# A change to a kernel

A Trainium2 kernel in Tile for eight cores. Each change is traced through the code before it is run; then its result is given, and at the end why.

## The inputs

From the reference program:

~~~python
kernel_name = 'mk_adaln_d1_jaxref_r8_4765b1'
~~~

The reference program's inputs, by name, type and shape, before any split over the cores:

~~~text
L0_attn_hidden_states: bfloat16 [8, 256, 256]
L0_attn_Wq: bfloat16 [256, 32, 64]
L0_attn_bq: bfloat16 [32, 64]
L0_attn_Wk: bfloat16 [256, 8, 64]
L0_attn_bk: bfloat16 [8, 64]
L0_attn_Wv: bfloat16 [256, 8, 64]
L0_attn_bv: bfloat16 [8, 64]
L0_attn_Wo: bfloat16 [32, 64, 256]
L0_attn_bo: bfloat16 [256]
L0_attn_sinks: bfloat16 [32]
L0_ffn_gate_w: bfloat16 [256, 64]
L0_ffn_bias: bfloat16 [64]
L0_ffn_w_gate: bfloat16 [64, 256, 96]
L0_ffn_w_up: bfloat16 [64, 256, 96]
L0_ffn_w_down: bfloat16 [64, 96, 256]
L0_ffn_ws_gate: bfloat16 [256, 96]
L0_ffn_ws_up: bfloat16 [256, 96]
L0_ffn_ws_down: bfloat16 [96, 256]
L0_c: bfloat16 [8, 256]
L0_wmod: bfloat16 [256, 1536]
~~~

## The kernel

This version passes the check below. Parts that the changes do not touch are left out, as marked.

~~~python
import numpy as np
import ml_dtypes
from concourse import mybir
import concourse.bass as bass
A = mybir.AluOpType
F = mybir.ActivationFunctionType
X = mybir.AxisListType
bf = mybir.dt.bfloat16
f32 = mybir.dt.float32
f32r = mybir.dt.float32r
f16 = mybir.dt.float16
ALL = ("core_a", "core_b", "hbm")
G8 = [list(range(8))]
def input_shard_spec():
    return {
        "L0_attn_hidden_states": (ALL, None, None),
        "L0_c": (ALL, None),
        "L0_ffn_w_gate": (ALL, None, None),
        "L0_ffn_w_up": (ALL, None, None),
        "L0_ffn_w_down": (ALL, None, None),
    }
def _consts():
    half = 32
    inv = (1.0 / np.float32(150000.0) ** (np.arange(half, dtype=np.float32) * np.float32(2.0) / np.float32(64))).astype(np.float32)
    t = np.arange(256, dtype=np.float32)
    fr = (t[:, None] * inv[None, :]).astype(np.float32)
    cos = np.tile(np.cos(fr).T.astype(np.float32), (4, 1))
    sin = np.tile(np.sin(fr).T.astype(np.float32), (4, 1))
    rope = np.concatenate([cos, sin], 1).astype(np.float32)
    idf = np.eye(128, dtype=np.float32)
    tri = (np.arange(128)[:, None] < np.arange(128)[None, :]).astype(np.float32)
    iota = np.repeat(np.arange(48, dtype=np.float32), 8)[None, :].repeat(128, 0)
    cb = np.concatenate([tri, np.ones((128, 128), np.float32), idf, iota], 1).astype(ml_dtypes.bfloat16)
    rep = np.zeros((64, 24, 128), np.float32)
    slot = np.arange(384)
    for r in range(8):
        for k in range(3):
            rep[8 * r + slot[128 * k:128 * k + 128] // 48, 3 * r + k, np.arange(128)] = 1
    rep = rep.reshape(64, -1).astype(ml_dtypes.bfloat16)
    srow = (slot % 48).reshape(3, 128).T.astype(np.float32)
    m = np.zeros((8, 8), np.float32)
    for r in range(8):
        m[r, :r] = 1.0 / 128
    msk = np.tile(m.reshape(1, 64), (128, 1))
    emask = np.zeros((128, 384), np.float32)
    emask[0:8] = np.tile(np.eye(8, dtype=np.float32), (1, 48))
    cf = np.concatenate([idf, srow, -srow, msk], 1).astype(np.float32)
    cb = np.concatenate([cb.astype(np.float32), emask], 1).astype(ml_dtypes.bfloat16)
    return rope, cb, rep, cf
def kernel(tc, ins, outs):
    nc = tc.nc
    out = outs[0]
    ins = {k: v[tuple(slice(None) for _ in v.shape)] for k, v in ins.items()}
    rope_n, cb_n, rep_n, cf_n = _consts()
    rope_d = nc.inline_tensor(rope_n, name="c_rope")
    cb_d = nc.inline_tensor(cb_n, name="c_bf")
    rep_d = nc.inline_tensor(rep_n, name="c_rep")
    cf_d = nc.inline_tensor(cf_n, name="c_f")
    V, S, P, T = nc.vector, nc.scalar, nc.gpsimd, nc.tensor
    with tc.sbuf_pool(name="w", bufs=1) as wp, tc.sbuf_pool(name="act", bufs=1) as ap:
        def load(name, shape, src, dt=bf, eng=None):
            t = wp.tile(shape, dt, name=name)
            (eng or nc.sync).dma_start(out=t[:], in_=src)
            return t
        wmod = ins["L0_wmod"].rearrange("(k p) n -> p k n", p=128)
        cT = load("cT", [128, 2], ins["L0_c"][0].rearrange("(k p) -> p k", p=128), eng=nc.scalar)
        xs = load("xs", [128, 2, 256], ins["L0_attn_hidden_states"][0].rearrange("(t p) m -> p t m", p=128))
        brow = wp.tile([1, 3584], bf, name="brow")
        bqv = ins["L0_attn_bq"].rearrange("(b j t) d -> b t j d", b=2, j=4)
        wm = wp.tile([128, 2, 1536], bf, name="wm")
        nc.sync.dma_start(out=wm[:, :, 0:512], in_=wmod[:, :, 0:512])
        cf = load("cf", [128, 198], cf_d[:, :], f32)
        for b in range(2):
            nc.gpsimd.dma_start(out=brow[:, 1024 * b:1024 * b + 1024].rearrange("o (t j d) -> o t j d", t=4, j=4), in_=bqv[b].unsqueeze(0))
        nc.gpsimd.dma_start(out=brow[:, 2048:2560], in_=ins["L0_attn_bk"].rearrange("h d -> (h d)").unsqueeze(0))
        wk = load("wk", [128, 2, 512], ins["L0_attn_Wk"].rearrange("(k p) h d -> p k (h d)", p=128))
        rope = load("rope", [128, 2, 256], rope_d[:, :].rearrange("p (a t) -> p a t", a=2), f32)
        wq = wp.tile([128, 2, 2, 4, 256], bf, name="wq")
        wqs = ins["L0_attn_Wq"].rearrange("(k p) (b j t) d -> p k b t j d", p=128, b=2, j=4)
        def loadq(b, t):
            for k in range(2):
                nc.sync.dma_start(out=wq[:, k, b, t].rearrange("p (j d) -> p j d", j=4), in_=wqs[:, k, b, t])
        loadq(0, 0)
        wv = load("wv", [128, 2, 512], ins["L0_attn_Wv"].rearrange("(k p) h d -> p k (h d)", p=128))
        nc.sync.dma_start(out=brow[:, 2560:3072], in_=ins["L0_attn_bv"].rearrange("h d -> (h d)").unsqueeze(0))
        loadq(0, 1)
        sink = load("sink", [128, 32], ins["L0_attn_sinks"].unsqueeze(0).to_broadcast([128, 32]))
        loadq(0, 2)
        for i in range(2):
            nc.sync.dma_start(out=brow[:, 3072 + 256 * i:3328 + 256 * i], in_=ins["L0_attn_bo"].unsqueeze(0))
        loadq(0, 3)
        for t in range(4):
            loadq(1, t)
        wo = load("wo", [128, 16, 256], ins["L0_attn_Wo"].rearrange("(c a) d m -> (a d) c m", a=2))
        nc.sync.dma_start(out=wm[:, :, 512:1536], in_=wmod[:, :, 512:1536])
        cb = load("cb", [128, 1152], cb_d[:, :])
        gw = load("gw", [128, 2, 64], ins["L0_ffn_gate_w"].rearrange("(k p) e -> p k e", p=128))
        ebias = load("ebias", [128, 64], ins["L0_ffn_bias"].unsqueeze(0).to_broadcast([128, 64]))
        wsg = load("wsg", [128, 2, 96], ins["L0_ffn_ws_gate"].rearrange("(k p) f -> p k f", p=128))
        wsu = load("wsu", [128, 2, 96], ins["L0_ffn_ws_up"].rearrange("(k p) f -> p k f", p=128))
        wsd = load("wsd", [96, 256], ins["L0_ffn_ws_down"][:, :])
        rep = load("rep", [64, 24, 128], rep_d[:, :].rearrange("e (k r) -> e k r", k=24))
        weg = load("weg", [128, 8, 2, 96], ins["L0_ffn_w_gate"].rearrange("e (k p) f -> p e k f", p=128))
        weu = load("weu", [128, 8, 2, 96], ins["L0_ffn_w_up"].rearrange("e (k p) f -> p e k f", p=128))
        wed = load("wed", [96, 8, 256], ins["L0_ffn_w_down"].rearrange("e f m -> f e m"))
        idf = cf[:, 0:128]
        srow = cf[:, 128:131]
        nsrow = cf[:, 131:134]
        tri = cb[:, 0:128]
        ones_b = cb[:, 128:256]
        idb = cb[:, 256:384]
        iota48 = cb[:, 384:768].rearrange("p (s e) -> p s e", e=8)
        emask = cb[0:8, 768:1152].rearrange("p (s e) -> p s e", e=8)
        h2all = ap.tile([128, 8, 512], bf, name="h2all")
        posall = ap.tile([128, 8, 24], bf, name="posall")
        totall = ap.tile([128, 8, 64], bf, name="totall")
        wall = ap.tile([128, 8, 16], bf, name="wall")
        yall = [ap.tile([128, 8, 256], bf, name="yall%d" % i) for i in range(3)]
        outall = [ap.tile([128, 8, 256], bf, name="outall%d" % i) for i in range(2)]
        pid = nc.gpsimd.partition_id()
        with tc.collective(
            replica_groups=G8,
            shared_outs=[h2all[:], posall[:], totall[:], wall[:]] + [y[:] for y in yall] + [o[:] for o in outall],
            sems=8,
        ) as cc:
            with tc.psum_pool(name="psA", bufs=1) as ps, tc.sbuf_pool(name="actA", bufs=1) as apa:
                attn_and_x1(nc, tc, ap, apa, ps, ins, dict(
                    cT=cT, xs=xs, cf=cf, wm=wm, brow=brow, wk=wk, rope=rope, wq=wq, wv=wv, sink=sink, wo=wo, idf=idf,
                    idb=idb, ones_b=ones_b, pid=pid, gw=gw, ebias=ebias), out_d := {})
            with tc.psum_pool(name="psB", bufs=1) as ps, tc.sbuf_pool(name="actB", bufs=1, reuse_waits="tile") as apb:
                moe(nc, tc, apb, ps, cc, out, dict(
                    out_d, idf=idf, idb=idb, tri=tri, cb=cb, ones_b=ones_b, iota48=iota48, emask=emask, srow=srow, nsrow=nsrow, xs=xs,
                    wsg=wsg, wsu=wsu, wsd=wsd, rep=rep, weg=weg, weu=weu, wed=wed, h2all=h2all,
                    posall=posall, totall=totall, wall=wall, yall=yall, outall=outall))
def attn_and_x1(nc, tc, gp, ap, ps, ins, c, res):
    with tc.manual_schedule(engines={mybir.EngineType.PE, mybir.EngineType.Activation, mybir.EngineType.DVE, mybir.EngineType.Pool}):
        _attn(nc, tc, gp, ap, ps, ins, c, res)
def _attn(nc, tc, gp, ap, ps, ins, c, res):
    V, S, P, T = nc.vector, nc.scalar, nc.gpsimd, nc.tensor
    idf = c["idf"]
    def pj(name, shape=(128, 512), dt=f32):
        return ps.tile(list(shape), dt, tag="pj", bufs=2, name=name)
    mhalf = gp.tile([128, 2], f32, name="mhalf")
    mrow = gp.tile([128, 8], f32, name="mrow")
    mmat = gp.tile([128, 8, 128], bf, name="mmat")
    hidz = gp.tile([96, 10, 128], bf, name="hidz")
    off = gp.tile([128, 8, 8], f32, name="off")
    onec = gp.tile([128, 1], f32, name="onec")
    gwf = gp.tile([128, 2, 64], f32, name="gwf")
    ebias2 = gp.tile([128, 64], f32, name="ebias2")
    modc2 = gp.tile([128, 4], f32, name="modc2")
    P.memset(mhalf[:], -0.5)
    one1 = ap.tile([1, 256], bf, name="one1")
    V.memset(one1[:], 1.0)
    wrm = ap.tile([128, 512], bf, name="wrm")
    V.memset(wrm[:], 0.0)
    wrs = ap.tile([128, 1], f32, name="wrs")
    V.memset(wrs[:], 0.0)
    S.activation(wrs[:], wrs[:], F.Exp)
    pw0 = ps.tile([128, 512], f32, tag="av", bufs=1, name="pw0")
    def warm(k, n=512):
        for _ in range(k):
            T.matmul(pw0[:, 0:n], wrm[:, 0:128], wrm[:, 0:n], start=True, stop=True)
    warm(8)
    vaug = ap.tile([128, 2, 8, 66], f16, name="vaug")
    P.memset(vaug[:, :, :, 64:66], 1.0)
    xs = c["xs"]
    st = ap.tile([128, 2, 6], f32, name="st")
    mv = ap.tile([128, 2, 2], f32, name="mv")
    ve = ap.tile([128, 2], f32, name="ve")
    rs = ap.tile([128, 2], f32, name="rs")
    xn = ap.tile([128, 2, 256], f32, name="xn")
    th = ap.tile([128, 2], f32, name="th")
    S.activation(th[:], c["cT"][:], F.Tanh, scale=0.5)
    sil = ap.tile([128, 2], f32, name="sil")
    silh = ap.tile([128, 2, 2], f16, name="silh")
    V.bn_stats(st[:, 0], xs[:, 0])
    V.scalar_tensor_tensor(sil[:], th[:], 1.0, c["cT"][:], A.add, A.mult)
    V.tensor_scalar(silh[:, :, 0], sil[:], 0.5, None, A.mult)
    V.scalar_tensor_tensor(silh[:, :, 1], sil[:], 0.5, silh[:, :, 0], A.mult, A.subtract)
    V.bn_stats(st[:, 1], xs[:, 1])
    for t in range(2):
        V.bn_aggr(mv[:, t], st[:, t])
# ... lines 184 to 192 left out
    modc = ap.tile([128, 4], f32, name="modc")
# ... lines 194 to 196 left out
    pb = ps.tile([128, 512], f32, tag="acc", bufs=1, name="pb")
# ... lines 198 to 202 left out
    bcol = ap.tile([128, 20], f32, name="bcol")
    for t in range(2):
        V.tensor_scalar(xn[:, t], xs[:, t], mv[:, t, 0:1], rs[:, t:t + 1], A.subtract, A.mult)
    hF = ap.tile([128, 2, 256], f32, name="hF")
    hh = ap.tile([128, 2, 256], f16, name="hh")
    hl = ap.tile([128, 2, 256], f16, name="hl")
# ... lines 209 to 218 left out
    sexp = ap.tile([128, 32], f32, name="sexp")
# ... lines 220 to 222 left out
    dall = ap.tile([128, 2, 2, 4, 4], f32, name="dall")
    rall = ap.tile([128, 2, 2, 4, 4], f32, name="rall")
    o = ap.tile([128, 2, 2, 4, 4, 64], f16, name="o")
    oT = ap.tile([128, 16, 256], f16, name="oT")
    idh = ap.tile([128, 128], f16, name="idh")
    row4 = gp.tile([128, 4, 256], f32, name="row4")
# ... lines 229 to 233 left out
    krh = [ap.tile([128, 2, 256], f16, tag="krh", bufs=2, name="krh") for _ in range(2)]
    krl = [ap.tile([128, 2, 256], f16, tag="krl", bufs=2, name="krl") for _ in range(2)]
    qrh = [ap.tile([128, 2, 256], f16, tag="qrh", bufs=8, name="qrh") for _ in range(8)]
    qrl = [ap.tile([128, 2, 256], f16, tag="qrl", bufs=8, name="qrl") for _ in range(8)]
    def proj(src):
        pq = pj("pq")
        for w in range(2):
            for k in range(2):
                for i, hx in enumerate((hh, hl)):
                    T.matmul(pq[:, w * 256:(w + 1) * 256], src(k)[:, w::2], hx[:, k], start=k == 0 and i == 0, stop=k == 1 and i == 1)
        return pq
    def rope_a(pq, bi):
        t1 = ap.tile([128, 2, 256], f32, tag="t1", bufs=3, name="t1")
        t2 = ap.tile([128, 2, 256], f32, tag="t2", bufs=3, name="t2")
        ev, od = pq[:, 0:256], pq[:, 256:512]
        be, bo_ = bcol[:, bi:bi + 1], bcol[:, bi + 1:bi + 2]
        V.scalar_tensor_tensor(t1[:, 0], ev, be, cos, A.add, A.mult)
        V.scalar_tensor_tensor(t2[:, 1], od, bo_, sin, A.add, A.mult)
        return t1, t2
    def rope_b(pq, bi, t1, t2):
        ev, od = pq[:, 0:256], pq[:, 256:512]
        be, bo_ = bcol[:, bi:bi + 1], bcol[:, bi + 1:bi + 2]
        V.scalar_tensor_tensor(t1[:, 1], od, bo_, cos, A.add, A.mult)
        V.scalar_tensor_tensor(t2[:, 0], ev, be, sin, A.add, A.mult)
    def rope_g(qf, t1, t2, w):
        P.tensor_tensor(qf[:, w], t1[:, w], t2[:, 1 - w], A.subtract if w == 0 else A.add)
    def split(qf, h, l):
        S.activation(h[:], qf[:], F.Copy)
        V.tensor_tensor(l[:], qf[:], h[:], A.subtract)
    def newqf():
        return ap.tile([128, 2, 256], f32, tag="qf", bufs=3, name="qf")
    def qsrc(i):
        return lambda k: c["wq"][:, k, i // 4, i % 4]
    def ksrc(b):
        return lambda k: c["wk"][:, k, 256 * b:256 * b + 256]
    def rest(pq, bi, key):
        qfs[key] = newqf()
        t1, t2 = rope_a(pq, bi)
        rope_b(pq, bi, t1, t2)
        rope_g(qfs[key], t1, t2, 0)
        rope_g(qfs[key], t1, t2, 1)
    def vproj(tt):
        pv = pj("pv")
        for k in range(2):
            T.matmul(pv[:], hh[:, k, tt * 128:(tt + 1) * 128], c["wv"][:, k], start=k == 0, stop=False)
        T.matmul(pv[:], one1[:, 0:128], brow[:, 2560:3072], start=False, stop=True)
        S.activation(vaug[:, tt, :, 0:64], pv[:].rearrange("p (g d) -> p g d", g=8), F.Copy)
    def scores(i, mid=()):
        ss = [ps.tile([128, 2, 512], f32, tag="s", bufs=2, name="s") for _ in range(2)]
# ... lines 283 to 292 left out
        for s in ss:
            p = ap.tile([128, 2, 2, 256], bf, tag="p", bufs=6, name="p")
# ... lines 295 to 301 left out
    def mask(p):
        P.affine_select(p[:, :, 0, 128:256], p[:, :, 0, 128:256], pattern=[[0, 2], [-1, 128]], compare_op=A.is_ge, fill=0.0, base=0, channel_multiplier=1)
        P.affine_select(p[:, :, 1, 0:128], p[:, :, 1, 0:128], pattern=[[0, 2], [1, 128]], compare_op=A.is_ge, fill=0.0, base=0, channel_multiplier=-1)
    def av_mm(n, p):
        b, half = n // 8, n % 2
        if half == 0:
            av = ps.tile([128, 2, 2, 65], f32, tag="av", bufs=1, name="av")
        else:
            av = pj("av1", (128, 2, 2, 65))
        for jj in range(2):
            g = 4 * b + 2 * half + jj
            for qt in range(2):
                for kt in range(2):
                    T.matmul(av[:, qt, jj, :], p[:, jj, kt, qt * 128:(qt + 1) * 128], vaug[:, kt, g, 0:65], start=kt == 0, stop=kt == 1)
        return av
    def norm(n, av):
        b, t, half = n // 8, (n // 2) % 4, n % 2
        jl = slice(2 * half, 2 * half + 2)
        V.tensor_tensor(dall[:, :, b, jl, t], av[:, :, :, 64], sv[:, b, jl, t].unsqueeze(1).to_broadcast([128, 2, 2]), A.add)
        V.reciprocal(rall[:, :, b, jl, t], dall[:, :, b, jl, t])
        V.tensor_tensor(o[:, :, b, jl, t, :], av[:, :, :, 0:64], rall[:, :, b, jl, t].unsqueeze(3).to_broadcast([128, 2, 2, 64]), A.mult)
    def trans(m, js=(0, 1, 2, 3)):
        b, t = m // 2, 2 * (m % 2)
        po = pj("po", [128, len(js), 2, 128], f16)
        for j in js:
            for qt in range(2):
                T.transpose(po[:, j - js[0], qt], o[:, qt, b, j, t:t + 2, :].rearrange("p a d -> p (a d)"), idh[:])
        c0 = 8 * b + t // 2 + 2 * js[0]
        S.activation(oT[:, c0:c0 + 2 * len(js) - 1:2, :], po[:].rearrange("p a q k -> p a (q k)"), F.Copy)
    def wo_mm(m, js=(0, 1, 2, 3)):
        b, t = m // 2, 2 * (m % 2)
        for j in js:
            ch = 8 * b + 2 * j + t // 2
            for qt in range(2):
                T.matmul(acc[:, qt * 256:(qt + 1) * 256], oT[:, ch, qt * 128:(qt + 1) * 128], c["wo"][:, ch], start=False, stop=m == 3 and j == 3, skip_group_check=True)
    def modrow(hb):
        pr = pj("pr")
        n = 0
        for k in range(2):
            for hl_ in range(2):
                T.matmul(pr[:], silb[:, k, hl_], c["wm"][:, k, 512 + hb * 512:1024 + hb * 512], start=n == 0, stop=n == 3)
                n += 1
        S.activation(row4[:, 2 * hb:2 * hb + 2], pr[:].rearrange("p (a m) -> p a m", a=2), F.Copy)
# ... lines 345 to 347 left out
    def copyh(j):
        S.activation(dst[j][0][:], qfs[j][:], F.Copy)
    def subl(j):
        V.tensor_tensor(dst[j][1][:], qfs[j][:], dst[j][0][:], A.subtract)
# ... lines 352 to 372 left out
    silb = ap.tile([128, 2, 2, 128], f16, name="silb")
    sg = ap.tile([128, 2, 256], f32, name="sg")
    gmax = ap.tile([128, 2, 256], f32, name="gmax")
    g2 = row4[:, 0:4:3]
    def prj(j):
        pq = proj(ksrc(1) if j == "k" else qsrc(j))
        rest(pq, 18 if j == "k" else 2 * j, j)
    PROJ = {0: [2], 1: [3, 4], 2: [5, "k"], 3: [6], 4: [7]}
    MID = {0: [1], 1: [2], 2: [3], 3: ["k"]}
    END = {2: [4], 3: [5], 4: [6], 5: [7]}
    SUB = {0: [1], 1: [2], 2: [3], 3: ["k"]}
    pend = {}
    for i in range(8):
# ... lines 386 to 394 left out
        if i == 1:
            acc = ps.tile([128, 512], f32, tag="acc", bufs=1, name="acc")
# ... lines 397 to 420 left out
        if i == 5:
# ... lines 422 to 435 left out
            V.tensor_copy(modc2[:, 0:2], pm2[:, 0:2])
            V.tensor_scalar(modc2[:, 2:4], pm2[:, 2:4], 1.0, None, A.add)
    wtile = ps.tile([128, 512], f32, tag="s", bufs=2, name="wtile")
    def warm2(n):
        for _ in range(n):
            T.matmul(wtile[:], idh[:], c["wo"][:, 0:2].rearrange("p a b -> p (a b)"), start=True, stop=True)
    warm2(3)
    av = av_mm(14, pend[7][0])
# ... lines 444 to 455 left out
    x1 = gp.tile([128, 2, 256], f32, name="x1")
    ga = row4[:, 0]
    st = ap.tile([128, 2, 6], f32, name="st2")
    mv = gp.tile([128, 2, 2], f32, name="mv2")
    ve = ap.tile([128, 2], f32, name="ve2")
    rs = gp.tile([128, 2], f32, name="rs2")
    def x1m(t):
        V.tensor_tensor(x1[:, t], acc[:, t * 256:(t + 1) * 256], ga, A.mult)
    def x1a(t):
        V.tensor_tensor(x1[:, t], x1[:, t], xs[:, t], A.add)
    def aggr(t):
        V.bn_aggr(mv[:, t], st[:, t])
    def vep(t):
        V.tensor_scalar(ve[:, t:t + 1], mv[:, t, 1:2], 1e-5, None, A.add)
        P.tensor_tensor(rs[:, t:t + 1], ve[:, t:t + 1], mhalf[:, 0:1], A.pow)
    x1m(0)
# ... lines 472 to 482 left out
    res["row4"] = row4
    res.update(mhalf=mhalf, mmat=mmat, hidz=hidz, off=off, onec=onec, gwf=gwf, ebias2=ebias2, modc2=modc2, acc=acc)
def moe(nc, tc, ap, ps, cc, out, c):
    with tc.manual_schedule(engines={mybir.EngineType.PE, mybir.EngineType.Activation, mybir.EngineType.DVE}):
        _moe(nc, tc, ap, ps, cc, out, c)
def _moe(nc, tc, ap, ps, cc, out, c):
    V, S, P, T = nc.vector, nc.scalar, nc.gpsimd, nc.tensor
    row4, idf, idb, xs, acc = c["row4"], c["idf"], c["idb"], c["xs"], c["acc"]
    sem_h, sem_p, sem_w, sem_y0, sem_y1, sem_y2, sem_o0, sem_o1 = cc.sems
    sem_y = (sem_y0, sem_y1, sem_y2)
    def bank(tag, shape, dt=f32, bufs=1, name="bk"):
        return ps.tile(shape, dt, tag=tag, bufs=bufs, name=name)
    x1 = c["x1"]
    mv, rs = c["mv"], c["rs"]
    wt = bank("px1", [128, 384], name="wt")
    def warm(n):
        for _ in range(n):
            T.matmul(wt[:], c["ones_b"], c["cb"][:, 384:768], start=True, stop=True)
    xn = ap.tile([128, 2, 256], f32, name="xn2")
    h2 = ap.tile([128, 2, 256], f32, name="h2")
    h2b = ap.tile([128, 2, 256], bf, name="h2b")
    h2T = ap.tile([128, 2, 256], f32, name="h2T")
    h2Tb = ap.tile([128, 2, 256], bf, name="h2Tb")
    for t in range(2):
        V.tensor_scalar(xn[:, t], x1[:, t], mv[:, t, 0:1], rs[:, t:t + 1], A.subtract, A.mult)
        P.tensor_tensor(h2[:, t], xn[:, t], row4[:, 2], A.mult)
        P.tensor_tensor(h2b[:, t], h2[:, t], row4[:, 1], A.add)
    modc2 = c["modc2"]
    for t in range(2):
        pt = bank("a", [128, 2, 128], bufs=2, name="pt2")
        for mh in range(2):
            T.transpose(pt[:, mh], xn[:, t, mh * 128:(mh + 1) * 128], idf)
        S.activation(h2T[:, 0, t * 128:(t + 1) * 128], pt[:, 0], F.Identity, bias=modc2[:, 0:1], scale=modc2[:, 2:3])
        V.tensor_scalar(h2T[:, 1, t * 128:(t + 1) * 128], pt[:, 1], modc2[:, 3:4], modc2[:, 1:2], A.mult, A.add)
    warm(2)
    cc.remote_dma_broadcast_einops(c["h2all"][:], h2b[:].rearrange("p t m -> p (t m)"), remote_sem=sem_h, repeat="R p f -> S p R f")
    P.tensor_copy(h2Tb[:], h2T[:])
    pl = bank("b", [128, 2, 64], bufs=2, name="pl")
    for t in range(2):
        for k in range(2):
            T.matmul(pl[:, t], h2T[:, k, t * 128:(t + 1) * 128], c["gwf"][:, k], start=k == 0, stop=k == 1)
    th = ap.tile([128, 2, 64], f32, name="thr")
    S.activation(th[:], pl[:], F.Tanh, scale=0.5)
    sb = ap.tile([128, 2, 64], f32, name="sb")
    V.tensor_tensor(sb[:], th[:], c["ebias2"][:].unsqueeze(1).to_broadcast([128, 2, 64]), A.add)
    sc = ap.tile([128, 2, 64], f32, name="sc")
    P.tensor_scalar(sc[:], th[:], 0.5, 0.5, A.mult, A.add)
    sb3 = sb[:].rearrange("p t (g i) -> p (t g) i", i=8)
    m1 = ap.tile([128, 16], f32, name="m1")
    V.tensor_reduce(m1[:], sb3, X.X, A.max)
    eq = ap.tile([128, 16, 8], f32, name="eq")
    V.tensor_tensor(eq[:], sb3, m1[:].unsqueeze(2).to_broadcast([128, 16, 8]), A.is_equal)
    V.scalar_tensor_tensor(eq[:], eq[:], -1e30, sb3, A.mult, A.add)
    gs = ap.tile([128, 16], f32, name="gs")
    V.tensor_reduce(gs[:], eq[:], X.X, A.max)
    V.tensor_tensor(gs[:], gs[:], m1[:], A.add)
    g8 = ap.tile([128, 2, 8], f32, name="g8")
    pen = ap.tile([128, 16], f32, name="pen")
    for t in range(2):
        V.max(g8[:, t], gs[:, t * 8:t * 8 + 8])
    for t in range(2):
        V.tensor_scalar(pen[:, t * 8:t * 8 + 8], gs[:, t * 8:t * 8 + 8], g8[:, t, 3:4], -1e30, A.is_lt, A.mult)
    V.tensor_tensor(eq[:], sb3, pen[:].unsqueeze(2).to_broadcast([128, 16, 8]), A.add)
    e8 = ap.tile([128, 2, 8], f32, name="e8")
    sel = ap.tile([128, 2, 64], bf, name="sel")
    eqt = eq[:].rearrange("p (t g) i -> p t (g i)", t=2)
    for t in range(2):
        V.max(e8[:, t], eqt[:, t])
    for t in range(2):
        V.tensor_scalar(sel[:, t], eqt[:, t], e8[:, t, 5:6], None, A.is_ge)
    warm(20)
    pp = bank("a", [128, 3, 64], bufs=2, name="pp")
    T.matmul(pp[:, 0], c["tri"], sel[:, 0], start=True, stop=True)
    T.matmul(pp[:, 1], c["tri"], sel[:, 1], start=True, stop=False)
    T.matmul(pp[:, 1], c["ones_b"], sel[:, 0], start=False, stop=True)
    T.matmul(pp[:, 2], c["ones_b"], sel[:, 0], start=True, stop=False)
    T.matmul(pp[:, 2], c["ones_b"], sel[:, 1], start=False, stop=True)
    uns = ap.tile([128, 2, 64], f32, name="uns")
    V.tensor_scalar(uns[:], sel[:], -300.0, 300.0, A.mult, A.add)
    msg = ap.tile([128, 8, 3, 8], bf, name="msg")
    tot = ap.tile([128, 64], bf, name="tot")
    S.activation(tot[:], pp[:, 2], F.Copy)
    V.tensor_tensor(msg[:, :, 0:2, :].rearrange("p s a e -> p a s e"), pp[:, 0:2].rearrange("p a (s e) -> p a s e", e=8),
                    uns[:].rearrange("p a (s e) -> p a s e", e=8), A.add)
    V.tensor_copy(msg[:, :, 2, :], pp[:, 2].rearrange("p (s e) -> p s e", e=8))
    cc.remote_dma_broadcast_einops(c["posall"][:], msg[:].rearrange("p s a e -> p s (a e)"), remote_sem=sem_p, rearrange="R p S f -> S p R f")
    cc.remote_dma_broadcast_einops(c["totall"][:], tot[:], remote_sem=sem_p, repeat="R p f -> S p R f")
    w = ap.tile([128, 2, 64], f32, name="w")
    P.tensor_tensor(w[:], sc[:], sel[:], A.mult)
    ws = ap.tile([128, 2], f32, name="ws")
    V.tensor_reduce(ws[:], w[:], X.X, A.add)
    V.reciprocal(ws[:], ws[:])
    wmsg = ap.tile([128, 8, 2, 8], bf, name="wmsg")
    for t in range(2):
        V.tensor_scalar(wmsg[:, :, t], w[:, t].rearrange("p (s e) -> p s e", e=8), ws[:, t:t + 1], 2.5, A.mult, A.mult)
    cc.remote_dma_broadcast_einops(c["wall"][:], wmsg[:].rearrange("p s a e -> p s (a e)"), remote_sem=sem_w, rearrange="R p S f -> S p R f")
    psg = bank("b", [96, 2, 256], bufs=2, name="psg")
    for k in range(2):
        T.matmul(psg[:, 0], c["wsg"][:, k], h2Tb[:, k], start=k == 0, stop=k == 1)
    for k in range(2):
        T.matmul(psg[:, 1], c["wsu"][:, k], h2Tb[:, k], start=k == 0, stop=k == 1)
    ssg = ap.tile([96, 256], f32, name="ssg")
    S.activation(ssg[:], psg[:, 0], F.Tanh, scale=0.5)
    V.scalar_tensor_tensor(ssg[:], ssg[:], 1.0, psg[:, 0], A.add, A.mult)
    hs = ap.tile([96, 256], bf, name="hs")
    V.scalar_tensor_tensor(hs[:], ssg[:], 0.5, psg[:, 1], A.mult, A.mult)
    fin = bank("fin", [128, 2, 256], name="fin")
    for t in range(2):
        T.matmul(fin[:, t], hs[:, t * 128:(t + 1) * 128], c["wsd"][:], start=t == 0, stop=False, skip_group_check=True)
    warm(6)
    cc.wait_inc(sem_p, 32, acquire=[c["posall"][:], c["totall"][:]])
    pa = c["posall"][:].rearrange("p r (a e) -> p r a e", a=3)
    off, off2 = c["off"], ap.tile([128, 8, 8], f32, name="off2")
    tt = pa[:, :, 2]
# ... lines 597 to 600 left out
    V.tensor_tensor(off2[:, 5:8], off2[:, 5:8], off2[:, 1:4], A.add)
    pos = ap.tile([128, 8, 2, 8], bf, name="pos")
    V.tensor_tensor(pos[:], pa[:, :, 0:2], off2[:].unsqueeze(2).to_broadcast([128, 8, 2, 8]), A.add)
    pof = bank("x", [128, 64], name="pof")
    for r in range(8):
        T.matmul(pof[:], c["mmat"][:, r], c["totall"][:, r], start=r == 0, stop=r == 7)
    pw = ap.tile([128, 2, 64], bf, name="pw")
    ppw = bank("a", [64, 256], bf, bufs=2, name="ppw")
    pwT = ap.tile([64, 256], bf, name="pwT")
    C = ap.tile([128, 24, 256], bf, name="C")
    cabs = ap.tile([128, 512], bf, name="cabs")
    srow, nsrow, rep = c["srow"], c["nsrow"], c["rep"]
    pairs = [(k, r2) for k in range(3) for r2 in range(4)]
    def cpair_mm(i):
        k, r2 = pairs[i]
        pc = bank("b", [128, 2, 256], bufs=2, name="pc")
        for q in range(2):
            T.matmul(pc[:, q], rep[:, 3 * (2 * r2 + q) + k], pwT[:], start=True, stop=True)
        return pc
    def cview(i):
        k, r2 = pairs[i]
        return C[:, 6 * r2 + k:6 * r2 + k + 4:3, :]
    def cpair(i, act=False):
        k, r2 = pairs[i]
        pc = cpair_mm(i)
        if act:
            S.activation(cabs[:], pc[:].rearrange("p a b -> p (a b)"), F.Square, bias=nsrow[:, k:k + 1])
            S.activation(cview(i), cabs[:].rearrange("p (a b) -> p a b", a=2), F.Relu, bias=c["onec"][:], scale=-1.0)
        else:
            V.tensor_scalar(cview(i), pc[:], srow[:, k:k + 1], None, A.is_equal)
    cc.wait_inc(sem_h, 16, acquire=[c["h2all"][:]])
    px = [bank("px%d" % i, [128, 48, 8], name="px%d" % i) for i in range(2)]
    D = []
    def mkD(r):
        d = ap.tile([128, 2, 48, 8], bf, tag="D", bufs=8, name="D")
        for t in range(2):
            V.tensor_tensor(d[:, t], pos[:, r, t].unsqueeze(1).to_broadcast([128, 48, 8]), c["iota48"], A.is_equal)
        D.append(d)
    def disp(r):
        for t in range(2):
            for mh in range(2):
                T.matmul(px[mh][:], c["h2all"][:, r, t * 256 + mh * 128:t * 256 + (mh + 1) * 128], D[r][:, t], start=r == 0 and t == 0, stop=r == 7 and t == 1)
    mkD(0)
    mkD(1)
    V.tensor_tensor(pw[:].rearrange("p t (s e) -> p t s e", e=8), msg[:, :, 0:2, :].rearrange("p s a e -> p a s e"),
                    pof[:].rearrange("p (s e) -> p s e", e=8).unsqueeze(1).to_broadcast([128, 2, 8, 8]), A.add)
    disp(0)
    for t in range(2):
        T.transpose(ppw[:, t * 128:(t + 1) * 128], pw[:, t], idb)
    S.activation(pwT[:], ppw[:], F.Copy)
    for r in range(2, 8):
        mkD(r)
    for r in range(1, 8):
        disp(r)
        if r in (1, 3, 5, 6, 7):
            cpair((0, 0, 0, 1, 0, 2, 3, 4)[r], act=r < 6)
    cc.wait_inc(sem_w, 16, acquire=[c["wall"][:]])
    pw2 = bank("x", [8, 48, 8], name="pw2")
    wall = c["wall"][:].rearrange("p r (a e) -> p r a e", a=2)
    def wslot(rs_):
        for r in rs_:
            for t in range(2):
                T.matmul(pw2[:], wall[:, r, t], D[r][:, t], start=r == 0 and t == 0, stop=r == 7 and t == 1)
    wslot(range(4))
    cpair(5, act=True)
    xe = ap.tile([128, 2, 8, 48], bf, name="xe")
    V.tensor_copy(xe[:, 0], px[0][:].rearrange("p s e -> p e s"))
    S.activation(xe[:, 1], px[1][:].rearrange("p s e -> p e s"), F.Copy)
    hidz = c["hidz"]
    pieces = []
    for k in range(3):
        for e in range(8):
            lo, hi = max(128 * k, 48 * e), min(128 * k + 128, 48 * e + 48)
            if lo < hi:
                pieces.append((k, e, lo, hi))
    ym = [ap.tile([128, 256], bf, name="ym%d" % i) for i in range(3)]
    pgs, sgts = [], []
    for hf in range(2):
        pg = bank("a", [96, 2, 4, 48], bufs=2, name="pg")
        for e4 in range(4):
            e = hf * 4 + e4
            for i, wt_ in enumerate((c["weg"], c["weu"])):
                for k in range(2):
                    T.matmul(pg[:, i, e4], wt_[:, e, k], xe[:, k, e], start=k == 0, stop=k == 1)
        sgt = ap.tile([96, 4, 48], f32, tag="sgt", bufs=2, name="sgt")
        S.activation(sgt[:], pg[:, 0], F.Tanh, scale=0.5)
        pgs.append(pg)
        sgts.append(sgt)
        if hf == 0:
            cpair(6)
        else:
            wslot(range(4, 8))
            cpair(7)
    for hf in range(2):
        sgt, pg = sgts[hf], pgs[hf]
        V.scalar_tensor_tensor(sgt[:], sgt[:], 1.0, pg[:, 0], A.add, A.mult)
        for n, (k, e, lo, hi) in enumerate(pieces):
            if e // 4 == hf:
                V.scalar_tensor_tensor(hidz[:, n, lo - 128 * k:hi - 128 * k], sgt[:, e % 4, lo - 48 * e:hi - 48 * e], 0.5,
                                       pg[:, 1, e % 4, lo - 48 * e:hi - 48 * e], A.mult, A.mult)
        if hf == 0:
            wsel = ap.tile([8, 8, 48], bf, name="wsel")
            V.tensor_tensor(wsel[:].rearrange("p e s -> p s e"), pw2[:], c["emask"], A.mult)
            pwc = bank("x", [128, 3], name="pwc")
            for k in range(3):
                T.matmul(pwc[:, k:k + 1], wsel[:].rearrange("p e s -> p (e s)")[:, 128 * k:128 * k + 128], c["ones_b"][0:8, 0:1], start=True, stop=True)
            wcol = ap.tile([128, 3], f32, name="wcol")
            V.tensor_copy(wcol[:], pwc[:])
            cpair(8, act=True)
        for k in ((0,), (1, 2))[hf]:
            py = bank(("px0", "px1", "px0")[k], [128, 256], name="py")
            mine = [(n, e) for n, (k2, e, lo, hi) in enumerate(pieces) if k2 == k]
            for q, (n, e) in enumerate(mine):
                T.matmul(py[:], hidz[:, n], c["wed"][:, e], start=q == 0, stop=q == len(mine) - 1)
            if k == 1:
                V.tensor_scalar(ym[k][:], py[:], wcol[:, k:k + 1], None, A.mult)
            else:
                S.activation(ym[k][:], py[:], F.Copy, scale=wcol[:, k:k + 1])
            cc.remote_dma_broadcast_einops(c["yall"][k][:], ym[k][:], remote_sem=sem_y[k], repeat="R p f -> S p R f")
    for i in range(9, 12):
        cpair(i, act=i == 10)
    for k in range(3):
        cc.wait_inc(sem_y[k], 16, acquire=[c["yall"][k][:]])
        for t in range(2):
            for r in range(8):
                T.matmul(fin[:, t], C[:, 3 * r + k, t * 128:(t + 1) * 128], c["yall"][k][:, r], start=False, stop=k == 2 and r == 7, skip_group_check=True)
    ob = [ap.tile([128, 256], bf, name="ob%d" % t) for t in range(2)]
    of = ap.tile([128, 2, 256], f32, name="of")
    for t in range(2):
        V.tensor_tensor(of[:, t], fin[:, t], row4[:, 3], A.mult)
        V.tensor_tensor(ob[t][:], of[:, t], x1[:, t], A.add)
        cc.remote_dma_broadcast_einops(c["outall"][t][:], ob[t][:], remote_sem=(sem_o0, sem_o1)[t], repeat="R p f -> S p R f")
    for t in range(2):
        cc.wait_inc((sem_o0, sem_o1)[t], 16, acquire=[c["outall"][t][:]])
        nc.sync.dma_start(out=out[:, t * 128:(t + 1) * 128, :].rearrange("r p m -> p r m"), in_=c["outall"][t][:])
~~~

## The check

Each version is built for the chip and then run in the instruction-level simulator with its race detector on. The run must end, and the outputs must be finite and agree with the reference within bounds. A version can fail by a data race, a semaphore race, a deadlock, NaN or inf, wrong values, a read of memory that it has not written, or a refusal by the build. The simulator fills memory that was never written with NaN and refuses most reads of bytes that still belong to an earlier tile. Tile gives a tile its slot at its first write; tiles of one tag take their slots in the order in which the code first writes them, while other ready work may be reordered; a deadlock over slots is found when the kernel is built.

## Change 1, to the kernel above

~~~diff
--- before.py
+++ after.py
@@ -31,21 +31,18 @@
     tri = (np.arange(128)[:, None] < np.arange(128)[None, :]).astype(np.float32)
     iota = np.repeat(np.arange(48, dtype=np.float32), 8)[None, :].repeat(128, 0)
     cb = np.concatenate([tri, np.ones((128, 128), np.float32), idf, iota], 1).astype(ml_dtypes.bfloat16)
-    rep = np.zeros((64, 24, 128), np.float32)
     slot = np.arange(384)
-    for r in range(8):
-        for k in range(3):
-            rep[8 * r + slot[128 * k:128 * k + 128] // 48, 3 * r + k, np.arange(128)] = 1
-    rep = rep.reshape(64, -1).astype(ml_dtypes.bfloat16)
+    rep = np.zeros((4, 32, 2, 3, 128), np.float32)
+    for r in range(2):
+        for t in range(3):
+            rep[:, 8 * r + slot[128 * t:128 * t + 128] // 48, r, t, np.arange(128)] = 1
+    rep = rep.reshape(128, -1).astype(ml_dtypes.bfloat16)
     srow = (slot % 48).reshape(3, 128).T.astype(np.float32)
     m = np.zeros((8, 8), np.float32)
     for r in range(8):
         m[r, :r] = 1.0 / 128
     msk = np.tile(m.reshape(1, 64), (128, 1))
-    emask = np.zeros((128, 384), np.float32)
-    emask[0:8] = np.tile(np.eye(8, dtype=np.float32), (1, 48))
     cf = np.concatenate([idf, srow, -srow, msk], 1).astype(np.float32)
-    cb = np.concatenate([cb.astype(np.float32), emask], 1).astype(ml_dtypes.bfloat16)
     return rope, cb, rep, cf
 def kernel(tc, ins, outs):
     nc = tc.nc
@@ -93,13 +90,13 @@
             loadq(1, t)
         wo = load("wo", [128, 16, 256], ins["L0_attn_Wo"].rearrange("(c a) d m -> (a d) c m", a=2))
         nc.sync.dma_start(out=wm[:, :, 512:1536], in_=wmod[:, :, 512:1536])
-        cb = load("cb", [128, 1152], cb_d[:, :])
+        cb = load("cb", [128, 768], cb_d[:, :])
         gw = load("gw", [128, 2, 64], ins["L0_ffn_gate_w"].rearrange("(k p) e -> p k e", p=128))
         ebias = load("ebias", [128, 64], ins["L0_ffn_bias"].unsqueeze(0).to_broadcast([128, 64]))
         wsg = load("wsg", [128, 2, 96], ins["L0_ffn_ws_gate"].rearrange("(k p) f -> p k f", p=128))
         wsu = load("wsu", [128, 2, 96], ins["L0_ffn_ws_up"].rearrange("(k p) f -> p k f", p=128))
         wsd = load("wsd", [96, 256], ins["L0_ffn_ws_down"][:, :])
-        rep = load("rep", [64, 24, 128], rep_d[:, :].rearrange("e (k r) -> e k r", k=24))
+        rep = load("rep", [128, 6, 128], rep_d[:, :].rearrange("e (k r) -> e k r", k=6))
         weg = load("weg", [128, 8, 2, 96], ins["L0_ffn_w_gate"].rearrange("e (k p) f -> p e k f", p=128))
         weu = load("weu", [128, 8, 2, 96], ins["L0_ffn_w_up"].rearrange("e (k p) f -> p e k f", p=128))
         wed = load("wed", [96, 8, 256], ins["L0_ffn_w_down"].rearrange("e f m -> f e m"))
@@ -110,18 +107,16 @@
         ones_b = cb[:, 128:256]
         idb = cb[:, 256:384]
         iota48 = cb[:, 384:768].rearrange("p (s e) -> p s e", e=8)
-        emask = cb[0:8, 768:1152].rearrange("p (s e) -> p s e", e=8)
         h2all = ap.tile([128, 8, 512], bf, name="h2all")
         posall = ap.tile([128, 8, 24], bf, name="posall")
         totall = ap.tile([128, 8, 64], bf, name="totall")
-        wall = ap.tile([128, 8, 16], bf, name="wall")
         yall = [ap.tile([128, 8, 256], bf, name="yall%d" % i) for i in range(3)]
         outall = [ap.tile([128, 8, 256], bf, name="outall%d" % i) for i in range(2)]
         pid = nc.gpsimd.partition_id()
         with tc.collective(
             replica_groups=G8,
-            shared_outs=[h2all[:], posall[:], totall[:], wall[:]] + [y[:] for y in yall] + [o[:] for o in outall],
-            sems=8,
+            shared_outs=[h2all[:], posall[:], totall[:]] + [y[:] for y in yall] + [o[:] for o in outall],
+            sems=7,
         ) as cc:
             with tc.psum_pool(name="psA", bufs=1) as ps, tc.sbuf_pool(name="actA", bufs=1) as apa:
                 attn_and_x1(nc, tc, ap, apa, ps, ins, dict(
@@ -129,9 +124,9 @@
                     idb=idb, ones_b=ones_b, pid=pid, gw=gw, ebias=ebias), out_d := {})
             with tc.psum_pool(name="psB", bufs=1) as ps, tc.sbuf_pool(name="actB", bufs=1, reuse_waits="tile") as apb:
                 moe(nc, tc, apb, ps, cc, out, dict(
-                    out_d, idf=idf, idb=idb, tri=tri, cb=cb, ones_b=ones_b, iota48=iota48, emask=emask, srow=srow, nsrow=nsrow, xs=xs,
+                    out_d, idf=idf, idb=idb, tri=tri, cb=cb, ones_b=ones_b, iota48=iota48, srow=srow, nsrow=nsrow, xs=xs,
                     wsg=wsg, wsu=wsu, wsd=wsd, rep=rep, weg=weg, weu=weu, wed=wed, h2all=h2all,
-                    posall=posall, totall=totall, wall=wall, yall=yall, outall=outall))
+                    posall=posall, totall=totall, yall=yall, outall=outall))
 def attn_and_x1(nc, tc, gp, ap, ps, ins, c, res):
     with tc.manual_schedule(engines={mybir.EngineType.PE, mybir.EngineType.Activation, mybir.EngineType.DVE, mybir.EngineType.Pool}):
         _attn(nc, tc, gp, ap, ps, ins, c, res)
@@ -483,12 +478,12 @@
     res["row4"] = row4
     res.update(mhalf=mhalf, mmat=mmat, hidz=hidz, off=off, onec=onec, gwf=gwf, ebias2=ebias2, modc2=modc2, acc=acc)
 def moe(nc, tc, ap, ps, cc, out, c):
-    with tc.manual_schedule(engines={mybir.EngineType.PE, mybir.EngineType.Activation, mybir.EngineType.DVE}):
+    with tc.manual_schedule(engines={mybir.EngineType.PE}):
         _moe(nc, tc, ap, ps, cc, out, c)
 def _moe(nc, tc, ap, ps, cc, out, c):
     V, S, P, T = nc.vector, nc.scalar, nc.gpsimd, nc.tensor
     row4, idf, idb, xs, acc = c["row4"], c["idf"], c["idb"], c["xs"], c["acc"]
-    sem_h, sem_p, sem_w, sem_y0, sem_y1, sem_y2, sem_o0, sem_o1 = cc.sems
+    sem_h, sem_p, sem_y0, sem_y1, sem_y2, sem_o0, sem_o1 = cc.sems
     sem_y = (sem_y0, sem_y1, sem_y2)
     def bank(tag, shape, dt=f32, bufs=1, name="bk"):
         return ps.tile(shape, dt, tag=tag, bufs=bufs, name=name)
@@ -517,7 +512,7 @@
     warm(2)
     cc.remote_dma_broadcast_einops(c["h2all"][:], h2b[:].rearrange("p t m -> p (t m)"), remote_sem=sem_h, repeat="R p f -> S p R f")
     P.tensor_copy(h2Tb[:], h2T[:])
-    pl = bank("b", [128, 2, 64], bufs=2, name="pl")
+    pl = bank("b2", [128, 2, 64], name="pl")
     for t in range(2):
         for k in range(2):
             T.matmul(pl[:, t], h2T[:, k, t * 128:(t + 1) * 128], c["gwf"][:, k], start=k == 0, stop=k == 1)
@@ -550,7 +545,7 @@
         V.max(e8[:, t], eqt[:, t])
     for t in range(2):
         V.tensor_scalar(sel[:, t], eqt[:, t], e8[:, t, 5:6], None, A.is_ge)
-    warm(20)
+    warm(18)
     pp = bank("a", [128, 3, 64], bufs=2, name="pp")
     T.matmul(pp[:, 0], c["tri"], sel[:, 0], start=True, stop=True)
     T.matmul(pp[:, 1], c["tri"], sel[:, 1], start=True, stop=False)
@@ -572,11 +567,11 @@
     ws = ap.tile([128, 2], f32, name="ws")
     V.tensor_reduce(ws[:], w[:], X.X, A.add)
     V.reciprocal(ws[:], ws[:])
-    wmsg = ap.tile([128, 8, 2, 8], bf, name="wmsg")
-    for t in range(2):
-        V.tensor_scalar(wmsg[:, :, t], w[:, t].rearrange("p (s e) -> p s e", e=8), ws[:, t:t + 1], 2.5, A.mult, A.mult)
-    cc.remote_dma_broadcast_einops(c["wall"][:], wmsg[:].rearrange("p s a e -> p s (a e)"), remote_sem=sem_w, rearrange="R p S f -> S p R f")
-    psg = bank("b", [96, 2, 256], bufs=2, name="psg")
+    pw = ap.tile([128, 2, 2, 4, 32], bf, name="pw")
+    P.memset(pw[:], 0.0)
+    for t in range(2):
+        V.tensor_scalar(pw[:, 1, t, :, 0:16], w[:, t].rearrange("p (j e) -> p j e", j=4), ws[:, t:t + 1], 2.5, A.mult, A.mult)
+    psg = bank("b2", [96, 2, 256], name="psg")
     for k in range(2):
         T.matmul(psg[:, 0], c["wsg"][:, k], h2Tb[:, k], start=k == 0, stop=k == 1)
     for k in range(2):
@@ -589,7 +584,7 @@
     fin = bank("fin", [128, 2, 256], name="fin")
     for t in range(2):
         T.matmul(fin[:, t], hs[:, t * 128:(t + 1) * 128], c["wsd"][:], start=t == 0, stop=False, skip_group_check=True)
-    warm(6)
+    warm(3)
     cc.wait_inc(sem_p, 32, acquire=[c["posall"][:], c["totall"][:]])
     pa = c["posall"][:].rearrange("p r (a e) -> p r a e", a=3)
     off, off2 = c["off"], ap.tile([128, 8, 8], f32, name="off2")
@@ -601,68 +596,52 @@
     V.tensor_tensor(off2[:, 5:8], off2[:, 5:8], off2[:, 1:4], A.add)
     pos = ap.tile([128, 8, 2, 8], bf, name="pos")
     V.tensor_tensor(pos[:], pa[:, :, 0:2], off2[:].unsqueeze(2).to_broadcast([128, 8, 2, 8]), A.add)
-    pof = bank("x", [128, 64], name="pof")
+    msgv = msg[:, :, 0:2, :].rearrange("p s a e -> p a s e").rearrange("p a (j s2) e -> p a j s2 e", j=4)
+    pof = bank("b2", [128, 64], name="pof")
     for r in range(8):
         T.matmul(pof[:], c["mmat"][:, r], c["totall"][:, r], start=r == 0, stop=r == 7)
-    pw = ap.tile([128, 2, 64], bf, name="pw")
-    ppw = bank("a", [64, 256], bf, bufs=2, name="ppw")
-    pwT = ap.tile([64, 256], bf, name="pwT")
+    ppw = bank("a", [128, 2, 256], bf, bufs=2, name="ppw")
+    pwT = ap.tile([128, 2, 256], bf, name="pwT")
     C = ap.tile([128, 24, 256], bf, name="C")
-    cabs = ap.tile([128, 512], bf, name="cabs")
-    srow, nsrow, rep = c["srow"], c["nsrow"], c["rep"]
-    pairs = [(k, r2) for k in range(3) for r2 in range(4)]
-    def cpair_mm(i):
-        k, r2 = pairs[i]
-        pc = bank("b", [128, 2, 256], bufs=2, name="pc")
+    srow, rep = c["srow"], c["rep"]
+    pairs = [(k, r) for k in range(3) for r in (0, 1, 4, 5)]
+    def cpair(i):
+        k, r = pairs[i]
+        pc = ps.tile([128, 2, 2, 256], f32, tag="b", bufs=1, name="pc")
         for q in range(2):
-            T.matmul(pc[:, q], rep[:, 3 * (2 * r2 + q) + k], pwT[:], start=True, stop=True)
-        return pc
-    def cview(i):
-        k, r2 = pairs[i]
-        return C[:, 6 * r2 + k:6 * r2 + k + 4:3, :]
-    def cpair(i, act=False):
-        k, r2 = pairs[i]
-        pc = cpair_mm(i)
-        if act:
-            S.activation(cabs[:], pc[:].rearrange("p a b -> p (a b)"), F.Square, bias=nsrow[:, k:k + 1])
-            S.activation(cview(i), cabs[:].rearrange("p (a b) -> p a b", a=2), F.Relu, bias=c["onec"][:], scale=-1.0)
-        else:
-            V.tensor_scalar(cview(i), pc[:], srow[:, k:k + 1], None, A.is_equal)
+            j = r // 2 + q
+            T.matmul(pc[:, q].rearrange("p a b -> p (a b)"), rep[32 * j:32 * j + 32, 3 * (r % 2) + k], pwT[32 * j:32 * j + 32].rearrange("p a b -> p (a b)"), start=True, stop=True)
+        wc = ap.tile([128, 2, 256], bf, tag="wc", bufs=2, name="wc")
+        S.activation(wc[:], pc[:, :, 1], F.Copy)
+        V.scalar_tensor_tensor(C[:, 3 * r + k:3 * r + k + 7:6, :], pc[:, :, 0], srow[:, k:k + 1], wc[:], A.is_equal, A.mult)
     cc.wait_inc(sem_h, 16, acquire=[c["h2all"][:]])
     px = [bank("px%d" % i, [128, 48, 8], name="px%d" % i) for i in range(2)]
     D = []
     def mkD(r):
         d = ap.tile([128, 2, 48, 8], bf, tag="D", bufs=8, name="D")
         for t in range(2):
-            V.tensor_tensor(d[:, t], pos[:, r, t].unsqueeze(1).to_broadcast([128, 48, 8]), c["iota48"], A.is_equal)
+            (P if r in (5, 7) else V).tensor_tensor(d[:, t], pos[:, r, t].unsqueeze(1).to_broadcast([128, 48, 8]), c["iota48"], A.is_equal)
         D.append(d)
     def disp(r):
         for t in range(2):
             for mh in range(2):
                 T.matmul(px[mh][:], c["h2all"][:, r, t * 256 + mh * 128:t * 256 + (mh + 1) * 128], D[r][:, t], start=r == 0 and t == 0, stop=r == 7 and t == 1)
-    mkD(0)
-    mkD(1)
-    V.tensor_tensor(pw[:].rearrange("p t (s e) -> p t s e", e=8), msg[:, :, 0:2, :].rearrange("p s a e -> p a s e"),
-                    pof[:].rearrange("p (s e) -> p s e", e=8).unsqueeze(1).to_broadcast([128, 2, 8, 8]), A.add)
+    for r in range(8):
+        mkD(r)
+        if r == 1:
+            for t in range(2):
+                V.tensor_tensor(pw[:, 0, t, :, 0:16].rearrange("p j (s e) -> p j s e", e=8), msgv[:, t],
+                                pof[:].rearrange("p (j s e) -> p j s e", j=4, e=8), A.add)
     disp(0)
-    for t in range(2):
-        T.transpose(ppw[:, t * 128:(t + 1) * 128], pw[:, t], idb)
+    for i in range(2):
+        for t in range(2):
+            T.transpose(ppw[:, i, t * 128:(t + 1) * 128], pw[:, i, t].rearrange("p j e -> p (j e)"), idb)
     S.activation(pwT[:], ppw[:], F.Copy)
-    for r in range(2, 8):
-        mkD(r)
     for r in range(1, 8):
         disp(r)
-        if r in (1, 3, 5, 6, 7):
-            cpair((0, 0, 0, 1, 0, 2, 3, 4)[r], act=r < 6)
-    cc.wait_inc(sem_w, 16, acquire=[c["wall"][:]])
-    pw2 = bank("x", [8, 48, 8], name="pw2")
-    wall = c["wall"][:].rearrange("p r (a e) -> p r a e", a=2)
-    def wslot(rs_):
-        for r in rs_:
-            for t in range(2):
-                T.matmul(pw2[:], wall[:, r, t], D[r][:, t], start=r == 0 and t == 0, stop=r == 7 and t == 1)
-    wslot(range(4))
-    cpair(5, act=True)
+        if r < 6:
+            cpair(r - 1)
+    cpair(5)
     xe = ap.tile([128, 2, 8, 48], bf, name="xe")
     V.tensor_copy(xe[:, 0], px[0][:].rearrange("p s e -> p e s"))
     S.activation(xe[:, 1], px[1][:].rearrange("p s e -> p e s"), F.Copy)
@@ -684,41 +663,23 @@
                     T.matmul(pg[:, i, e4], wt_[:, e, k], xe[:, k, e], start=k == 0, stop=k == 1)
         sgt = ap.tile([96, 4, 48], f32, tag="sgt", bufs=2, name="sgt")
         S.activation(sgt[:], pg[:, 0], F.Tanh, scale=0.5)
-        pgs.append(pg)
-        sgts.append(sgt)
-        if hf == 0:
-            cpair(6)
-        else:
-            wslot(range(4, 8))
-            cpair(7)
-    for hf in range(2):
-        sgt, pg = sgts[hf], pgs[hf]
         V.scalar_tensor_tensor(sgt[:], sgt[:], 1.0, pg[:, 0], A.add, A.mult)
         for n, (k, e, lo, hi) in enumerate(pieces):
             if e // 4 == hf:
                 V.scalar_tensor_tensor(hidz[:, n, lo - 128 * k:hi - 128 * k], sgt[:, e % 4, lo - 48 * e:hi - 48 * e], 0.5,
                                        pg[:, 1, e % 4, lo - 48 * e:hi - 48 * e], A.mult, A.mult)
-        if hf == 0:
-            wsel = ap.tile([8, 8, 48], bf, name="wsel")
-            V.tensor_tensor(wsel[:].rearrange("p e s -> p s e"), pw2[:], c["emask"], A.mult)
-            pwc = bank("x", [128, 3], name="pwc")
-            for k in range(3):
-                T.matmul(pwc[:, k:k + 1], wsel[:].rearrange("p e s -> p (e s)")[:, 128 * k:128 * k + 128], c["ones_b"][0:8, 0:1], start=True, stop=True)
-            wcol = ap.tile([128, 3], f32, name="wcol")
-            V.tensor_copy(wcol[:], pwc[:])
-            cpair(8, act=True)
-        for k in ((0,), (1, 2))[hf]:
-            py = bank(("px0", "px1", "px0")[k], [128, 256], name="py")
-            mine = [(n, e) for n, (k2, e, lo, hi) in enumerate(pieces) if k2 == k]
-            for q, (n, e) in enumerate(mine):
-                T.matmul(py[:], hidz[:, n], c["wed"][:, e], start=q == 0, stop=q == len(mine) - 1)
-            if k == 1:
-                V.tensor_scalar(ym[k][:], py[:], wcol[:, k:k + 1], None, A.mult)
-            else:
-                S.activation(ym[k][:], py[:], F.Copy, scale=wcol[:, k:k + 1])
-            cc.remote_dma_broadcast_einops(c["yall"][k][:], ym[k][:], remote_sem=sem_y[k], repeat="R p f -> S p R f")
-    for i in range(9, 12):
-        cpair(i, act=i == 10)
+    for k in range(3):
+        py = bank(("px0", "px1", "px0")[k], [128, 256], name="py")
+        mine = [(n, e) for n, (k2, e, lo, hi) in enumerate(pieces) if k2 == k]
+        for q, (n, e) in enumerate(mine):
+            T.matmul(py[:], hidz[:, n], c["wed"][:, e], start=q == 0, stop=q == len(mine) - 1)
+        if k == 1:
+            V.tensor_copy(ym[k][:], py[:])
+        else:
+            S.activation(ym[k][:], py[:], F.Copy)
+        cc.remote_dma_broadcast_einops(c["yall"][k][:], ym[k][:], remote_sem=sem_y[k], repeat="R p f -> S p R f")
+    for i in range(6, 12):
+        cpair(i)
     for k in range(3):
         cc.wait_inc(sem_y[k], 16, acquire=[c["yall"][k][:]])
         for t in range(2):
~~~

### Trace

1. Hunks in order.
 - `_consts`: `rep` becomes [128, 768], and `emask` goes from `cb`.
 - `kernel`: `cb` becomes [128,768] and `rep` [128,6,128]; `wall` leaves `shared_outs`, and `sems=7`.
 - `moe`: `manual_schedule` keeps only PE. ACT and DVE become free.
 - `_moe` front: seven semaphores are unpacked, `pl` and `psg` move to tag `b2`, and the warm counts change.
 - Weights: `wmsg` and its broadcast go; `pw` [128,2,2,4,32] gets a Pool memset and a weight write.
 - Middle: `pof` moves to `b2`; `ppw`/`pwT` become [128,2,256]; a new `cpair` uses a two-bank `pc` and a `wc` tile; D tiles 5 and 7 go to Pool.
 - Tail: `wslot`, `pw2`, `wsel` and `wcol` go; `ym` becomes a plain copy; the `py` loop moves after both halves.

2. Names. `cc.sems` has 7 entries, and the unpack lists h, p, y0, y1, y2, o0, o1: 7. `emask`, `wall`, `wcol`, `cabs` and `sem_w` have no remaining printed use. `nsrow` is still passed and still sliced from `cf[:, 131:134]`. `iota48 = cb[:, 384:768]` ends exactly at the new width: 128+128+128+384 = 768.

3. Constants. In `rep[:, 8 * r + slot[...] // 48, r, t, np.arange(128)] = 1`, the advanced indices are adjacent, so each of the 4 row groups gets 128 ones. Rows used within a group are 8r+e, that is 0..15; rows 16..31 stay zero. The columns flatten to 6×128, with index 3r+t, which matches the load with `k=6`.

4. PSUM banks in psB. `px0` 1, `px1` 1, `a` 2, `b2` 1, `fin` 1, and `b` with [128,2,2,256] f32 = 4096 B, so 2 banks. The sum is 8 of 8. The old tag `x` is gone. A two-bank tile is nothing new to this kernel: tag `s` in psA is [128,2,512] f32.

5. `pw` contents. Does any transpose read unwritten bytes? `P.memset(pw[:], 0.0)` covers all 512 elements per partition. The weight line writes `[:, 1, t, :, 0:16]` from `w` viewed as j=4, e=16, so rank s = 2j+s2 sits at offset 8·s2+e. The position write at r == 1 fills `[:, 0, t, :, 0:16]` from `msgv[:, t]`, shape [128,4,2,8], with `pof` as the single PSUM input. Columns 16..31 stay zero. The memset and the DVE writes overlap in one tile, so Tile orders them.

6. Transposes. Four of them run, i, t in {0,1}, each [128,128] bf16 into `ppw[:, i, t*128:...]`. All 512 columns of 128 partitions are written, at unit step and even length, in 1 KiB of one bank. `S.activation(pwT...)` then copies everything. Partition 32j+8·s2+e of `pwT` holds position (i=0) and weight (i=1).

7. `cpair` by hand. `pairs` has r in (0,1,4,5).
 - i=0: k=0, r=0. q=0 gives j=0, operands at partitions 0..31; q=1 gives j=1, partitions 32..63. The `rep` column is 0. Ranks selected are 2j+r%2 = 0 and 2. C slots `0:7:6` are 0 and 6, which are 3·0 and 3·2.
 - i=5: k=1, r=1. j is 0, 1; `rep` column 4; slots 4 and 10, so ranks 1 and 3.
 - i=11: k=2, r=5. j is 2, 3; `rep` column 5; slots `17:24:6` are 17 and 23, so ranks 5 and 7, and 24 is the tile's bound.
 All 24 slots are written over 12 trips: each trip two, with ranks {0,2},{1,3},{4,6},{5,7}.

8. Row tiles. Could two row tiles write one PSUM bank together? The Trainium skill's PSUM page states that TensorE writes from different row tiles into one bank collide. Here `pc[:, q]` is 512 fp32, so q=0 owns one bank and q=1 the other. The next trip's `pc` (one slot) is written only after ACT's `wc` copy and DVE's read release the previous tile, and both of those wait for the two matmuls. Start partitions 0/32/64/96 with K=32 are legal row tiles, equal in `rep` and `pwT`, and N=512 fits.

9. `wc` and C. ACT reads `pc[:, :, 1]` and DVE reads `pc[:, :, 0]` of the same banks. Are those two engines unordered? The `scalar_tensor_tensor` takes `wc[:]` as an input, so it follows the ACT copy. It has one PSUM tensor input and one SBUF input, and computes (position == srow)·weight. `wc` has two slots; the third waits for the DVE read of the first, which depends on nothing later.

10. Values. Formerly the weight was gathered on the owner into `wcol` and scaled `ym`. Now C carries it on the receiver. The receiver's own `w` is the same quantity, with 2.5 and `ws` applied. An unselected token has weight 0 and a position near 300 or above, doubly excluded. A position past 47 matches no `srow`, as in dispatch. Positions below 256 are exact in bf16. Rounding moves but stays bf16 in size.

11. Freed engines. PE keeps program order. Tag `b2`: `pl` is read by `th`; `psg` follows, and its last read makes `hs`, which the `fin` matmuls need before PE reaches `pof`. Tag `a`: `pt2`, `pt2`, `pp`, `ppw`, `pg`, `pg`; each earlier reader needs only matmuls already issued. `px1`: `wt` ends at `warm(3)`, then `px[1]`, then `py`. `px0`: `px[0]`, `py` 0, `py` 2, with `xe` and `ym` copies between. No PE instruction needs a product of a later one. D has 8 slots for 8 tiles, so `mkD` never waits for a slot.

12. Could DVE, now free, read `posall` before its data lands? `cc.wait_inc(sem_p, 32, acquire=[c["posall"][:], c["totall"][:]])` names the bytes, and `pos` derives from `posall`. The final output DMAs on sync, which was already a free engine, rely on the same `acquire` form for `outall`. `sem_p` still receives two broadcasts, matching 32; `sem_h` and each `sem_y` receive one, matching 16.

13. Removed wait. `cc.wait_inc(sem_w, 16...)` guarded only `wall`; its readers in `wslot` are gone too. The `yall` tiles are written once by each peer, so no reuse hangs on that wait.

14. Pool work. D tiles 5 and 7 use `is_equal` on SBUF operands only (`pos`, `iota48`), so GpSimd's lack of PSUM access is not touched. `pos` comes from DVE, a cross-engine dependency that Tile's semaphores cover. Where Pool places its sends and waits relative to `mkD` is the scheduler's matter. By data, `mkD` needs `sem_p` only, while every `sem_y` send follows dispatch, so no cycle appears in the printed code.

15. Tail. Each `py` k sums its pieces: 3, 4 and 3, ten in all, from `hidz`, whose per-half writes both precede the loop in the code. `ym` is copied by DVE for k=1 and ACT otherwise, and its shape is unchanged. `fin` still has one start, at t=0, with t=1 overwriting cleared bits.

16. SBUF. `rep` falls from 6144 to 1536 B, `cb` by 768, `wall` by 256; `pw`, `pwT` and `wc` add about 2.3 KiB less `cabs`. The total shrinks.

17. Weighing. Every suspicion closed on a printed line. The riskiest new access is the paired row-tile matmul into `pc`, closed by `pc[:, q]` giving each row tile its own bank and by the single `b` slot. The remaining doubt is the freed ACT/DVE schedule and the Pool queue order. The forecast is that the version should pass.

Verdict before the run: it passes the check (chance of passing: 83 in 100).

### Result

The version was refused by the build.

~~~text
AssertionError: tensor_tensor on nc.gpsimd: is_equal with in0 dt.bfloat16, in1 dt.bfloat16 and out dt.bfloat16 has no Pool-engine datapath: with a floating-point out the Pool engine runs only pow, or add, subtract and mult on floating-point inputs (neuron-cc: NCC_IBIR766 "the Pool engine only supports pow/add/subtract/mult for float TensorTensor", or NCC_IXCG966 / NCC_IXCG083 when in0 is a 32- or 64-bit integer); use nc.vector.tensor_tensor
~~~

## Trying a fix

The build refuses a tensor_tensor on nc.gpsimd: is_equal with bfloat16 in0, in1 and out has no Pool datapath; for a floating-point out only pow, add, subtract and mult exist. In `mkD` the changed line `(P if r in (5, 7) else V).tensor_tensor(...)` issues exactly that: `pos` is bf, `iota48` is a slice of the bf tile `cb`, and `d` is bf. D tiles 0 to 4 go to V; at r == 5, t == 0 the call goes to P and the assertion fires; r == 7 would fire it too. A repair has to give each of the eight tiles its 0/1 comparison on an engine that has it. VectorE, which made all eight before, does. Other dtypes for `d` or `pos` would leave is_equal with a floating-point out on Pool. The remaining printed Pool tensor_tensor calls use mult, add, subtract or pow.

~~~diff
--- before.py
+++ after.py
@@ -621,5 +621,5 @@
         d = ap.tile([128, 2, 48, 8], bf, tag="D", bufs=8, name="D")
         for t in range(2):
-            (P if r in (5, 7) else V).tensor_tensor(d[:, t], pos[:, r, t].unsqueeze(1).to_broadcast([128, 48, 8]), c["iota48"], A.is_equal)
+            V.tensor_tensor(d[:, t], pos[:, r, t].unsqueeze(1).to_broadcast([128, 48, 8]), c["iota48"], A.is_equal)
         D.append(d)
     def disp(r):
~~~

With all eight D tiles on V, no printed Pool instruction compares floats, so this refusal goes. D keeps its eight slots and same values, and SBUF and PSUM totals do not move. The refusal stopped the build inside `mkD`, so what follows is untested: the four transposes into `ppw`, the K=32 row tiles at partitions 0 to 96, the two-bank `pc`, and the freed ACT and DVE order. By hand these close, with psB at 8 banks of 8, so a pass is likely. Chance of passing: 84 in 100.

The patched version passed the check.

The run confirms the cause and that the rest of change 1 passes the check; the patched version was not run on a chip. The patch cures the fault and gives up Pool's share of the D tiles, 5 and 7. One sentence is too wide: "Other dtypes for `d` or `pos` would leave is_equal with a floating-point out" holds for floating dtypes of `d`; an integer `d` has no floating-point output.

## Why change 1 failed

The rule that decides comes from the message: whether Pool can run a `tensor_tensor` depends on its ALU operation and dtypes, not only on where its operands lie. Before change 1 `mkD` named `V` for all eight tiles, so the comparison was never offered to Pool. The patched version has that form again: the illegal instruction is gone and the values computed are the same.

On a chip. The build refuses this version, so no program exists and nothing reaches a chip.

The trace in hindsight. Step 14 went wrong. It took up the very line, "D tiles 5 and 7 use `is_equal` on SBUF operands only", and closed it because PSUM was not touched. It assumed that legal memory makes a legal instruction; the operation was never tested against the engine.

The printed code gave a warning. No other Pool `tensor_tensor` in it makes a comparison, while every printed `is_equal` of the kernel before the change ran on `V`. The Pool comparison in `mask` is `affine_select`, a different instruction.

Step 17 then called the paired row-tile matmul the riskiest access and named the Pool work only for queue order. The counts recounted hold: 8 PSUM banks, C slots up to 23, ten pieces, and the semaphore totals. The patched version keeps all of those parts and passes.

To carry over. When a change moves a `tensor_tensor` to `nc.gpsimd`, check its ALU operation and dtypes as well as its memories: with a floating-point output only `pow`, or `add`, `subtract` and `mult` on floating-point inputs, build there, so a `tensor_tensor` comparison such as `is_equal` with such an output has to stay on `nc.vector`.
